# A change to a kernel

A Trainium2 kernel in raw Bass. Each change is traced through the code before it is run; then its result is given, and at the end why.

## The inputs

From the reference program:

~~~python
kernel_name = 'mk_gnn_ffn_d2_gnn_r16_41ebc5'
~~~

The reference program's inputs, by name, type and shape:

~~~text
x: float32 [6250, 256]
src: int32 [100000]
dst: int32 [100000]
edge_weight: float32 [100000]
L0_gnn_weight_l: float32 [256, 256]
L0_gnn_bias_l: float32 [256]
L0_gnn_weight_r: float32 [256, 256]
L0_gnn_bias_r: float32 [256]
L0_ffn_Wr: float32 [256, 8]
L0_ffn_br: float32 [8]
L0_ffn_W1: float32 [8, 256, 256]
L0_ffn_b1: float32 [8, 256]
L0_ffn_g1: float32 [8, 256]
L0_ffn_be1: float32 [8, 256]
L0_ffn_m1: float32 [8, 256]
L0_ffn_v1: float32 [8, 256]
L0_ffn_W2: float32 [8, 256, 256]
L0_ffn_b2: float32 [8, 256]
L0_ffn_g2: float32 [8, 256]
L0_ffn_be2: float32 [8, 256]
L0_ffn_m2: float32 [8, 256]
L0_ffn_v2: float32 [8, 256]
L0_ffn_Wo: float32 [8, 256, 256]
L0_ffn_bo: float32 [8, 256]
L1_gnn_weight: float32 [256, 256]
L1_gnn_bias: float32 [256]
L1_ffn_router_w: float32 [32, 256]
L1_ffn_router_b: float32 [32]
L1_ffn_W1: float32 [32, 256, 64]
L1_ffn_b1: float32 [32, 64]
L1_ffn_W2: float32 [32, 64, 256]
L1_ffn_b2: float32 [32, 256]
~~~

## The kernel

This version passes the check below. Parts that the changes do not touch are left out, as marked.

~~~python
from contextlib import ExitStack, contextmanager
import numpy as np
import concourse.bass as bass
from concourse import mybir
F32 = mybir.dt.float32
F32R = mybir.dt.float32r
BF16 = mybir.dt.bfloat16
I32 = mybir.dt.int32
U32 = mybir.dt.uint32
ALU = mybir.AluOpType
ACT = mybir.ActivationFunctionType
AX = mybir.AxisListType
P = 128
N_NODES = 6250
D = 256
F = D // P
# ... lines 17 to 21 left out
GT = 7
# ... lines 23 to 44 left out
def build(nc, x, src, dst, wgt, wl, wr, bl, br, gw, gbr, w1, b1, g1, be1, m1, v1,
          w2, b2, g2, be2, m2, v2, wo, bo, lw, lb, rw, rb, mw1, mb1, mw2, mb2, out):
    ctx = ExitStack()
    with ctx:
# ... lines 49 to 51 left out
        def sem(name):
            if lent[0]:
                return lent[0].pop(0)
            return ctx.enter_context(nc.semaphore(name))
        @contextmanager
        def borrowed(handles):
            lent[0] = list(handles)
            yield
            lent[0] = None
# ... lines 61 to 63 left out
        ident = sb("ident", [P, P])
# ... lines 65 to 73 left out
        bank = [ctx.enter_context(nc.psum_tensor(f"bank{i}", [P, 512], F32)) for i in range(8)]
        acc = sb("acc", [P, GT, D])
        part = sb("part", [P, GT, D])
        xn = sb("xn", [P, GT, D])
# ... lines 78 to 88 left out
        class LN:
            def __init__(s, n):
# ... lines 91 to 95 left out
                s.xn = sem(f"{n}_xn")
                s.tr = sem(f"{n}_tr")
                s.xt = sem(f"{n}_xt")
# ... lines 99 to 109 left out
        def ln_newton(dve, g, s):
# ... lines 111 to 121 left out
            dve.wait_ge(s.tr, g * GT)
        def ln_normalise(s, acc, xn, tiles):
            for k in tiles:
                nc.vector.tensor_scalar(xn[:, k, :], acc[:, k, :], mv[:, k, 0:1], rstd[:, k:k + 1],
                                        ALU.subtract, ALU.mult).then_inc(s.xn, 1)
        def ln_vector(dve, g, s, acc=acc, xn=xn):
# ... lines 128 to 130 left out
            ln_normalise(s, acc, xn, range(GT))
        def ln_root(act, g, s):
            act.wait_ge(s.var, g + 1)
            act.wait_ge(s.xn, g * GT)
            nc.scalar.activation(rstd[:, :], ve[:, :], ACT.Sqrt).then_inc(s.sd, 1)
        def ln_transpose(pe, g, s, xn=xn):
            for k in range(GT):
                pe.wait_ge(s.xn, g * GT + k + 1)
                pe.wait_ge(s.xt, g * GT + (k - 1 if k >= 2 else 0))
                for f in range(F):
                    last = nc.tensor.transpose(bank[k % 2][:, f * P:(f + 1) * P],
                                               xn[:, k, f * P:(f + 1) * P], ident[:, :])
                last.then_inc(s.tr, 1)
        def transposed(k):
            return bank[k % 2][:, 0:D].rearrange("p (f t) -> p f t", f=F)
        with ExitStack() as c1:
            def sb1(name, shape, dt=F32):
                return c1.enter_context(nc.sbuf_tensor(name, shape, dt))
            s_const = sem("s_const")
            s_zero = sem("s_zero")
            s_ezero = sem("s_ezero")
            s_eload = sem("s_eload")
            s_econv = sem("s_econv")
            s_etr = sem("s_etr")
            s_ecol = sem("s_ecol")
            s_w1 = sem("s_w1")
            s_bsum = sem("s_bsum")
            s_xin = [sem(f"s_xin{b}") for b in range(2)]
            s_mm = sem("s_mm")
            s_hcopy = sem("s_hcopy")
            s_hst = sem("s_hst")
            s_add1 = sem("s_add1")
            s_add2 = sem("s_add2")
            s_bst = sem("s_bst")
            s_idx = sem("s_idx")
            s_win = sem("s_win")
            s_winb = sem("s_winb")
            s_far = sem("s_far")
            s_farsum = sem("s_farsum")
            ln1 = LN("ln1")
            with ExitStack() as cc, nc.Block() as block:
                erow_i = sb1("erow_i", [TR, 3, GT, P], I32)
# ... lines 173 to 179 stand in the diff
                xb = (acc, part)
                idx_p = sb1("idx_p", [P, 1], I32)
                iota_i = sb1("iota_i", [P, SPAN], I32)
                rel_n = sb1("rel_n", [P, EDGE_TILES])
                node_i = sb1("node_i", [P, EDGE_TILES], I32)
                win_f = sb1("win_f", [1, EGROUPS])
                ones = sb1("ones", [P, P])
                far = sb1("far", [P, EDGE_TILES])
                far_n = sb1("far_n", [P, 3])
                outside = sb1("outside", [P, EDGE_TILES])
                far_all = sb1("far_all", [P, 1])
                @block.gpsimd
                def _(pool):
                    nc.gpsimd.memset(ident[:, :], 0.0).then_inc(s_idx, 1)
                    nc.gpsimd.memset(lower[:, :], 1.0).then_inc(s_idx, 1)
                    pool.wait_ge(s_idx, 2)
                    nc.gpsimd.affine_select(out=ident[:, :], in_=ident[:, :], compare_op=ALU.not_equal,
                                            fill=1.0, base=0, pattern=[[-1, P]],
                                            channel_multiplier=1).then_inc(s_const, 1)
                    nc.gpsimd.affine_select(out=lower[:, :], in_=lower[:, :], compare_op=ALU.is_gt,
                                            fill=0.0, base=0, pattern=[[-1, P]],
                                            channel_multiplier=1).then_inc(s_const, 1)
                    nc.gpsimd.iota(idx_p[:, :], pattern=[[0, 1]], base=ROWS,
                                   channel_multiplier=1).then_inc(s_const, 1)
                    nc.gpsimd.iota(iota_i[:, :], pattern=[[1, SPAN]], base=0,
                                   channel_multiplier=0).then_inc(s_const, 1)
                    first = node_i[:, :].rearrange("p (t j) -> p t j", t=NTILES)
                    nc.gpsimd.iota(first[:, :, 0:REACH], pattern=[[P, NTILES], [0, REACH]], base=-P,
                                   channel_multiplier=0).then_inc(s_const, 1)
                    nc.gpsimd.iota(first[:, :, REACH:], pattern=[[P, NTILES], [0, EDGE_TILES // NTILES - REACH]],
                                   base=0, channel_multiplier=0).then_inc(s_const, 1)
# ... lines 211 to 213 left out
                def _(sp):
                    for n, a in enumerate((src, dst, wgt)):
                        to = erow_i[:, n] if n < 2 else erow_i[:, n].bitcast(F32)
                        sp.dma_start(to, a.rearrange("(j r p) -> r j p", r=TR, p=P)).then_inc(s_eload, 16)
                    sp.dma_start(win_i[:, :], dst.rearrange("(g e) -> e g", e=U * P)[0:1, :],
                                 allow_slow_non_contiguous=True).then_inc(s_win, 16)
                    sp.dma_start(wlr[:, :, 0, :], wl.rearrange("(f p) d -> p f d", p=P)).then_inc(s_w1, 16)
                    sp.dma_start(wlr[:, :, 1, :], wr.rearrange("(f p) d -> p f d", p=P)).then_inc(s_w1, 16)
                    sp.dma_start(biases[:, 0, :], bl.partition_broadcast(P)).then_inc(s_w1, 16)
                    sp.dma_start(biases[:, 1, :], br.partition_broadcast(P)).then_inc(s_w1, 16)
                    sp.dma_start(xb[0][:, :, :], node_rows(x, 0)).then_inc(s_xin[0], 16)
                    def group(g, b, last=False):
                        if not last:
                            wait_apart(sp, s_add1, g * GT)
                            sp.dma_start(xb[1 - b][:, :, :], node_rows(x, g + 1)).then_inc(s_xin[1 - b], 16)
                        wait_apart(sp, s_hcopy, g * GT + GT)
                        sp.dma_start(node_rows(h_tab[0], g), hbuf[:, :, :]).then_inc(s_hst, 16)
                        wait_apart(sp, s_add2, g + 1)
                        sp.dma_start(node_rows(acc_tab[0][0], g), base[:, :, :]).then_inc(s_bst, 16)
                    with sp.Fori(0, GROUPS // 2) as i:
                        group(i * 2, 0)
                        group(i * 2 + 1, 1)
                    group(GROUPS - 1, 0, last=True)
                    sp.wait_ge(s_hst, 16 * GROUPS)
                    sp.wait_ge(s_bst, 16 * GROUPS)
                    sp.wait_ge(s_ezero, 16 * (5 * (TABLES[0] - 1) + 2))
                @block.scalar
                def _(act):
                    act.wait_ge(s_zero, 1)
                    act.dma_start(acc_tab[0][0][ROWS:TABLE_ROWS, :], zeros[:, 0:D]).then_inc(s_ezero, 16)
                    for u in range(1, TABLES[0]):
                        flat = acc_tab[0][u].rearrange("(p r) d -> p (r d)", p=P)
                        for c in range(5):
                            act.dma_start(flat[:, c * 2560:(c + 1) * 2560], zeros[:, :]).then_inc(s_ezero, 16)
                    act.dma_start(h_tab[0][ROWS:H_ROWS, :], zeros[0:SPAN, 0:D]).then_inc(s_ezero, 16)
                    for n, col in enumerate((src_f, dst_f, wgt_f)):
                        for j in range(GT):
                            act.wait_ge(s_etr, n * GT + j + 1)
                            nc.scalar.activation(col[:, j * TR:(j + 1) * TR],
                                                 bank[(n * GT + j) % 2][:, 0:TR], ACT.Copy).then_inc(s_ecol, 1)
                    def group(g, last=False):
# ... lines 255 to 269 stand in the diff
                    group(GROUPS - 1, last=True)
                @block.tensor
                def _(pe):
                    pe.wait_ge(s_const, 1)
                    for n in range(3):
                        for j in range(GT):
                            i = n * GT + j
                            if n < 2:
                                pe.wait_ge(s_econv, n + 1)
                                rows = erow_f[:, n, j, :]
                            else:
                                pe.wait_ge(s_eload, 48)
                                rows = erow_i[:, 2, j, :].bitcast(F32)
                            if i >= 2:
                                pe.wait_ge(s_ecol, i - 1)
                            nc.tensor.transpose(bank[i % 2][:, 0:TR], rows,
                                                ident[0:TR, 0:TR]).then_inc(s_etr, 1)
                    pe.wait_ge(s_const, 7)
                    pe.wait_ge(s_winb, 2)
                    nc.tensor.matmul(bank[7][:, 0:EGROUPS], ones[0:1, :], win_f[:, :],
                                     start=True, stop=True).then_inc(s_winb, 1)
                    pe.wait_ge(s_far, 9)
# ... lines 292 to 310 stand in the diff
                    dve.wait_ge(s_const, 6)
                    nc.vector.tensor_copy(dump_row[:, :], idx_p[:, :])
                    nc.vector.tensor_copy(iota_w[:, :], iota_i[:, :])
                    nc.vector.tensor_copy(rel_n[:, :], node_i[:, :]).then_inc(s_bsum, 1)
                    dve.wait_ge(s_win, 16)
                    nc.vector.tensor_copy(win_f[:, :], win_i[:, :]).then_inc(s_winb, 2)
                    dve.wait_ge(s_eload, 48)
                    for n in range(2):
                        nc.vector.tensor_copy(erow_f[:, n], erow_i[:, n]).then_inc(s_econv, 1)
                    dve.wait_ge(s_winb, 3)
                    dve.wait_ge(s_ecol, 2 * GT)
                    nc.vector.tensor_tensor(rel_f[:, :].rearrange("p (g u) -> p g u", u=U),
                                            dst_f[:, :].rearrange("p (g u) -> p g u", u=U),
                                            bank[7][:, 0:EGROUPS].unsqueeze(2).broadcast_to([P, EGROUPS, U]),
                                            ALU.subtract).then_inc(s_far, 1)
                    dve.wait_ge(s_far, 1)
                    nc.vector.tensor_scalar(far[:, :], rel_f[:, :], float(SPAN), None, ALU.is_ge).then_inc(s_far, 1)
                    dve.wait_ge(s_far, 2)
                    nc.vector.scalar_tensor_tensor(far[:, :], rel_f[:, :], 0.0, far[:, :], ALU.is_lt, ALU.add,
                                                   accum_out=far_n[:, 0:1]).then_inc(s_far, 1)
                    dve.wait_ge(s_bsum, 1)
                    nc.vector.tensor_tensor(rel_n[:, :], dst_f[:, :], rel_n[:, :], ALU.subtract).then_inc(s_far, 1)
                    dve.wait_ge(s_far, 4)
                    nc.vector.tensor_scalar(outside[:, :], rel_n[:, :], float(2 * P), None, ALU.is_ge).then_inc(s_far, 1)
                    dve.wait_ge(s_far, 5)
                    nc.vector.scalar_tensor_tensor(outside[:, :], rel_n[:, :], 0.0, outside[:, :], ALU.is_lt, ALU.add,
                                                   accum_out=far_n[:, 1:2]).then_inc(s_far, 1)
                    dve.wait_ge(s_far, 6)
                    def between(a):
                        return a[:, :].rearrange("p (t j) -> p t j", t=NTILES)[:, :, REACH:-REACH]
                    nc.vector.tensor_scalar(between(outside), between(rel_n), float(P), None, ALU.is_ge).then_inc(s_far, 1)
                    dve.wait_ge(s_far, 7)
                    nc.vector.tensor_reduce(far_n[:, 2:3], between(outside), AX.XY, ALU.add).then_inc(s_far, 1)
                    dve.wait_ge(s_far, 8)
                    nc.vector.tensor_reduce(far_all[:, :], far_n[:, :], AX.X, ALU.add).then_inc(s_far, 1)
                    dve.wait_ge(s_far, 9)
                    dve.wait_ge(s_farsum, 1)
                    nc.vector.tensor_scalar(apart[:, :], bank[6][0:1, 0:1], 1.0, None, ALU.min).then_inc(s_far, 1)
                    dve.wait_ge(s_w1, 64)
# ... lines 350 to 355 stand in the diff
                        ln_variance(dve, g, ln1)
# ... lines 357 to 369 stand in the diff
                                                biases[:, 0, :].unsqueeze(1).broadcast_to([P, GT, D]),
                                                ALU.add).then_inc(s_add2, 1)
                    scales(0, 0, 0)
                    with dve.Fori(0, GROUPS // 2) as i:
                        group(i * 2, 0, i)
                        group(i * 2 + 1, 1, i + 1)
                    group(GROUPS - 1, 0, None, last=True)
        def edge_block(layer, gather_f, scatter_f, scatter_rows):
            n = f"e{layer}"
            s_row = [sem(f"{n}_row{b}") for b in range(2)]
            s_weights = sem(f"{n}_weights")
            s_count = sem(f"{n}_count")
            s_stage = sem(f"{n}_stage")
            s_gather = [[sem(f"{n}_gather{b}{u}") for u in range(U)] for b in range(2)]
            s_sum = sem(f"{n}_sum")
            s_copy = sem(f"{n}_copy")
            s_scatter = [sem(f"{n}_scatter{u}") for u in range(U)]
            s_zero = sem(f"{n}_zero")
            s_clear = sem(f"{n}_clear")
            with ExitStack() as c2, nc.Block() as block:
                def sb2(name, shape, dt=F32):
                    return c2.enter_context(nc.sbuf_tensor(f"{n}_{name}", shape, dt))
                zeros = sb2("zeros", [P, 2560])
                row = [sb2(f"row{b}", [P, U * P], I32) for b in range(2)]
                wmat = sb2("wmat", [P, 2, U, P])
                junk = sb2("junk", [P, U, P])
                count = sb2("count", [P, 2, U])
                t_idx = sb2("t_idx", [P, U])
                gidx = [sb2(f"gidx{b}", [P, U], I32) for b in range(2)]
                sidx = [sb2(f"sidx{b}", [P, U], I32) for b in range(2)]
                got = sb2("got", [P, 2, U, D])
# ... lines 401 to 517 left out
                def _(act):
                    with act.If(act.value_load(apart[:, :], min_val=0, max_val=1) == 1):
                        def body(i):
                            for b in range(2):
                                g = i * 2 + b
                                for u in range(U):
# ... lines 524 to 526 left out
                                    nc.scalar.activation(summed[:, b, u, :], bank[b * U + u][:, 0:D],
                                                         ACT.Copy).then_inc(s_copy, 1)
                        pairs_of(act, body)
        pair0 = [sem(f"pair0_{j}") for j in range(25)]
        with borrowed(pair0), ExitStack() as c2, nc.Block() as block:
# ... lines 532 to 665 left out
            def _(act):
                with act.If(act.value_load(apart[:, :], min_val=0, max_val=1) == 0):
                    def mix_copy(g, b):
                        act.wait_ge(s_mix, g + 1)
                        nc.scalar.activation(mix[b][:, :], bank[b][0:SPAN, :], ACT.Copy).then_inc(s_mixc, 1)
                    def sum_copy(g, b, early=False):
                        for u in range(U):
# ... lines 673 to 675 left out
                            nc.scalar.activation(summed[:, b, u, :], bank[2 + u][:, 0:D], ACT.Copy).then_inc(s_copy, 1)
# ... lines 677 to 689 left out
        with borrowed(pair0):
# ... lines 691 to 711 left out
        with ExitStack() as c3, nc.Block() as block:
# ... lines 713 to 730 left out
            s_xlo = sem("f_xlo")
            s_mm = [sem(f"f_mm{i}") for i in range(3)]
# ... lines 733 to 824 left out
            def _(act):
                act.wait_ge(s_bn, 1)
                nc.scalar.activation(scl[:, :, :, :], bnt[:, :, :, :], ACT.Sqrt).then_inc(s_bnroot, 1)
                for i in range(NPIECE):
                    act.wait_ge(s_wraw[i % 3], i // 3 * 16 + 16)
                    nc.scalar.activation(whi[i // EXPERTS0][:, i % EXPERTS0], raw[i % 3], ACT.Copy).then_inc(s_whi, 1)
                act.wait_ge(s_bn, 10)
                def operand(g):
                    act.wait_ge(s_xlo, g * GT)
                    for k in range(GT):
                        act.wait_ge(ln3.tr, g * GT + k + 1)
                        nc.scalar.activation(xraw[:, :, k * P:(k + 1) * P], transposed(k), ACT.Copy).then_inc(ln3.xt, 1)
                def upper_parts(g):
                    act.wait_ge(s_mm[0], g * (NS * F))
                    for k in range(GT):
                        act.wait_ge(ln3.xt, g * GT + k + 1)
                        nc.scalar.activation(xhi[:, :, k * P:(k + 1) * P], xraw[:, :, k * P:(k + 1) * P],
                                             ACT.Copy).then_inc(s_xhi, 1)
# ... lines 843 to 845 left out
                def gates(g):
                    for k in range(GT):
                        act.wait_ge(s_gtr, g * GT + k + 1)
                        act.wait_ge(s_gbo, g * GT)
                        nc.scalar.activation(gateT[:, k * P:(k + 1) * P], bank[k % 2][0:EXPERTS0, 0:P],
                                             ACT.Copy).then_inc(s_gt, 1)
                def group(g, last):
                    def relus(l, j):
                        si, e = STEPS[j]
                        n = SUBS[si][1] * P
                        for m in range(F):
                            act.wait_ge(s_mm[l], g * (NS * F) + j * F + m + 1)
# ... lines 858 to 863 left out
                        if l == 0:
                            if j >= 2:
                                act.wait_ge(s_mm[1], g * (NS * F) + (j - 1) * F)
                        else:
                            if j:
                                act.wait_ge(s_mm[2], g * OUTS + tiles_before(j))
                        nc.scalar.activation(hhi[l][j % (2 - l)][:, :, 0:n], rl[:, l, :, 0:n], ACT.Copy).then_inc(s_hi[l], 1)
# ... lines 871 to 885 left out
                    for k in range(GT):
                        act.wait_ge(ln4.tr, g * GT + k + 1)
                        nc.scalar.activation(x4[:, :, k * P:(k + 1) * P], transposed(k), ACT.Copy).then_inc(ln4.xt, 1)
# ... lines 889 to 892 left out
                    for k in range(GT):
                        act.wait_ge(s_hmm, g * GT + k + 1)
                        nc.scalar.activation(part[:, k, :], bank[2 + k % 2][:, 0:D], ACT.Copy).then_inc(s_hcopy, 1)
# ... lines 896 to 903 left out
            def _(pe):
                pe.wait_ge(s_small, 16 * 15)
                pe.wait_ge(s_wlo, NPIECE)
                def head(g, n):
                    ln_transpose(pe, g, ln3, xn)
                    pe.wait_ge(ln3.xt, g * GT + GT)
# ... lines 910 to 916 left out
                def gate_products(g):
                    for k in range(GT):
# ... lines 919 to 923 left out
                        nc.tensor.transpose(bank[k % 2][0:EXPERTS0, 0:P], gate[:, k, :], ident[:, :]).then_inc(s_gtr, 1)
# ... lines 925 to 930 left out
                def group(g, last_group):
                    pe.wait_ge(s_hcopy, g * GT)
                    pe.wait_ge(s_xhi, g * GT + GT)
                    pe.wait_ge(s_xlo, g * GT + GT)
                    def layer(l, j):
# ... lines 936 to 944 left out
                        for m in range(F):
# ... lines 946 to 951 left out
                            last.then_inc(s_mm[l], 1)
                    def output(j):
# ... lines 954 to 957 left out
                        for k in range(w):
# ... lines 959 to 967 left out
                            last.then_inc(s_mm[2], 1)
# ... lines 969 to 979 left out
                    ln_transpose(pe, g, ln4, xn4)
                    for k in range(GT):
                        pe.wait_ge(ln4.xt, g * GT + k + 1)
# ... lines 983 to 993 left out
            def _(dve):
# ... lines 995 to 997 left out
                steps = [
# ... lines 999 to 1004 left out
                    lambda: nc.vector.tensor_tensor(shf[:, :, :, :], bnp[:, :, 0], bnp[:, :, 3], ALU.subtract),
# ... lines 1006 to 1011 left out
                for i in range(NPIECE):
                    dve.wait_ge(s_whi, i + 1)
                    nc.vector.tensor_tensor(wlo[i // EXPERTS0][:, i % EXPERTS0], raw[i % 3],
                                            whi[i // EXPERTS0][:, i % EXPERTS0].bitcast(F32),
                                            ALU.subtract).then_inc(s_wlo, 1)
# ... lines 1017 to 1023 left out
                def logits(g):
                    dve.wait_ge(s_glog, g + 1)
                    base = g * 7
# ... lines 1027 to 1029 left out
                    dve.wait_ge(s_gate, base + 1)
                    nc.vector.tensor_reduce(gm[:, :], glog[:, :, :], AX.X, ALU.max).then_inc(s_gate, 1)
                    dve.wait_ge(s_gate, base + 2)
                    nc.vector.tensor_tensor(glog[:, :, :], glog[:, :, :],
                                            gm[:, :].unsqueeze(2).broadcast_to([P, GT, EXPERTS0]),
                                            ALU.subtract).then_inc(s_gate, 1)
                def lower_parts(g):
                    for k in range(GT):
                        dve.wait_ge(s_xhi, g * GT + k + 1)
                        nc.vector.tensor_tensor(xlo[:, :, k * P:(k + 1) * P], xraw[:, :, k * P:(k + 1) * P],
                                                xhi[:, :, k * P:(k + 1) * P].bitcast(F32), ALU.subtract).then_inc(s_xlo, 1)
                def gates(g):
                    base = g * 7
                    dve.wait_ge(s_gexp, g + 1)
                    nc.vector.tensor_reduce(gm[:, :], gate[:, :, :], AX.X, ALU.add).then_inc(s_gate, 1)
                    dve.wait_ge(s_gate, base + 4)
                    nc.vector.reciprocal(gm[:, :], gm[:, :]).then_inc(s_gate, 1)
                    dve.wait_ge(s_gate, base + 5)
# ... lines 1048 to 1050 left out
                    dve.wait_ge(s_gate, base + 6)
# ... lines 1052 to 1060 left out
                def group(g, last):
                    def lower_half(l, j):
                        n = SUBS[STEPS[j][0]][1] * P
                        dve.wait_ge(s_hi[l], g * NS + j + 1)
                        nc.vector.tensor_tensor(hlo[l][j % (2 - l)][:, :, 0:n], rl[:, l, :, 0:n],
                                                hhi[l][j % (2 - l)][:, :, 0:n].bitcast(F32),
                                                ALU.subtract).then_inc(s_lo[l], 1)
                    def add_out(j):
                        si, e = STEPS[j]
                        k0, w = SUBS[si]
                        for k in range(w):
                            i = tiles_before(j) + k
                            dve.wait_ge(s_mm[2], g * OUTS + i + 1)
# ... lines 1074 to 1078 left out
                    for j in range(NS + 2):
# ... lines 1080 to 1089 left out
                        if not last:
                            if j == AHEAD:
                                dve.wait_ge(ln4.xn, g * GT)
                                dve.wait_ge(tb3.used, (g + 1) * (N - 1) + N - 1)
                                ln_stats(g + 1, ln3, pre)
                            if j == AHEAD + 1:
                                ln_variance(dve, g + 1, ln3)
                            if j == AHEAD + 3:
                                ln_newton(dve, g + 1, ln3)
                                ln_normalise(ln3, pre, xn, range(0, 2))
                            if j == AHEAD + 4:
                                ln_normalise(ln3, pre, xn, range(2, 5))
                            if j == AHEAD + 5:
                                ln_normalise(ln3, pre, xn, range(5, GT))
                    if not last:
                        dve.wait_ge(ln3.xn, (g + 2) * GT)
                    dve.wait_ge(s_out, g * OUTS + OUTS)
                    dve.wait_ge(s_lo[1], g * NS + NS)
                    ln_vector(dve, g, ln4, acc, xn4)
                    dve.wait_ge(ln4.xn, g * GT + GT)
                    nc.vector.tensor_tensor(acc[:, :, :], acc[:, :, :],
                                            lbs[:, :].unsqueeze(1).broadcast_to([P, GT, D]), ALU.add).then_inc(s_base, 1)
                    if not last:
                        logits(g + 1)
                        lower_parts(g + 1)
                        gates(g + 1)
                dve.wait_ge(tb3.used, N - 1)
                ln_vector(dve, 0, ln3, pre, xn)
                logits(0)
                lower_parts(0)
                gates(0)
# ... lines 1121 to 1127 stand in the diff
            s_got = [sem(f"n1_got{r}") for r in range(RING)]
            s_gidx = sem("n1_gidx")
            s_msg = sem("n1_msg")
            s_hi = sem("n1_hi")
            s_lo = sem("n1_lo")
            s_hot = sem("n1_hot")
            s_prod = sem("n1_prod")
            s_accin = sem("n1_accin")
            s_sum = sem("n1_sum")
            s_stats = sem("n1_stats")
            s_aggr = sem("n1_aggr")
            s_var = sem("n1_var")
            s_sd = sem("n1_sd")
            s_newton = sem("n1_newton")
            s_xn = sem("n1_xn")
            s_tr = sem("n1_tr")
            s_xt = sem("n1_xt")
            s_xsplit = sem("n1_xsplit")
            s_log = sem("n1_log")
            s_pick = sem("n1_pick")
            s_oh = sem("n1_oh")
            s_ohtr = sem("n1_ohtr")
            s_oht = sem("n1_oht")
            s_wt = sem("n1_wt")
            s_wup = sem("n1_wup")
            s_wsplit = sem("n1_wsplit")
            s_sel = sem("n1_sel")
            s_selc = sem("n1_selc")
            s_h = sem("n1_h")
            s_r = sem("n1_r")
            s_used = sem("n1_used")
            s_y = sem("n1_y")
# ... lines 1160 to 1178 left out
            xnt = sb4("n1_xnt", [P, 2, F, P])
# ... lines 1180 to 1199 left out
            PIECES = ((0, GT * P, acc), (GT * P, GT * P, part), (2 * GT * P, EXPERTS1 * HID1 - 2 * GT * P, xn))
# ... lines 1201 to 1229 left out
            def _(pool):
                with pool.If(pool.value_load(apart[:, :], min_val=0, max_val=1) == 0):
                    nc.gpsimd.iota(iota_i[:, :], pattern=[[1, 2 * P]], base=0, channel_multiplier=0).then_inc(s_node, 1)
                    first = node_i[:, :].rearrange("p (t j) -> p t j", t=NTILES)
                    nc.gpsimd.iota(first[:, :, 0:REACH], pattern=[[P, NTILES], [0, REACH]], base=-P,
                                   channel_multiplier=0).then_inc(s_node, 1)
                    nc.gpsimd.iota(first[:, :, REACH:], pattern=[[P, NTILES], [0, EDGE_TILES // NTILES - REACH]],
                                   base=0, channel_multiplier=0).then_inc(s_node, 1)
                    pool.wait_ge(s_gidx, 1)
                    for s in range(EGROUPS):
                        if s == RING:
                            nc.gpsimd.iota(io_i[:, :], pattern=[[1, EXPERTS1]], base=0, channel_multiplier=0).then_inc(s_sel, 1)
# ... lines 1242 to 1244 left out
                            nc.gpsimd.affine_select(out=v, in_=v, compare_op=ALU.not_equal, fill=0.0, base=0,
# ... lines 1246 to 1281 left out
            def _(act):
                with act.If(act.value_load(apart[:, :], min_val=0, max_val=1) == 0):
                    def messages(s):
                        act.wait_ge(s_got[s % RING], (s // RING + 1) * (16 * U))
                        for u in range(U):
                            c = s * U + u
                            last = nc.scalar.activation(got[:, s % RING, u, :], got[:, s % RING, u, :], ACT.Copy,
# ... lines 1289 to 1293 left out
                        nc.scalar.activation(mhi[:, s % 2, :, :], got[:, s % RING, :, :], ACT.Copy).then_inc(s_hi, 1)
                    messages(0)
                    for s in range(SLOTS):
# ... lines 1297 to 1312 left out
                        if t is not None:
# ... lines 1314 to 1319 left out
                            nc.scalar.activation(xnt[:, t % 2, :, :], turned, ACT.Copy).then_inc(s_xt, 1)
                            if t >= 2 * GS:
                                act.wait_ge(s_h, (t // GS - 1) * PAIRS)
                            nc.scalar.activation(xnh[:, b, :, at:at + P], turned, ACT.Copy).then_inc(s_xt, 1)
                        t = tile_at(s, AT_MASK)
                        if t is not None:
# ... lines 1326 to 1329 left out
                            nc.scalar.activation(ohT[:, b, at:at + P], bank[3][0:EXPERTS1, P:2 * P], ACT.Copy)
                            nc.scalar.activation(ohTb[:, b, at:at + P], bank[3][0:EXPERTS1, P:2 * P],
                                                 ACT.Copy).then_inc(s_oht, 1)
                        if s in WEIGHT_SLOTS:
# ... lines 1334 to 1336 left out
                            nc.scalar.activation(w1h[:, :, at:at + n], raw(i), ACT.Copy).then_inc(s_wup, 1)
            @block.tensor
            def _(pe):
                with pe.If(pe.value_load(apart[:, :], min_val=0, max_val=1) == 0):
# ... lines 1341 to 1354 left out
                    def hidden(n):
# ... lines 1356 to 1362 left out
                        to = bank[n % 2][:, 0:w]
                        for f in range(F):
                            hi_w, lo_w = w1h[:, f, q * P:(q + 1) * P], w1l[:, f, q * P:(q + 1) * P]
                            hi_x, lo_x = xnh[:, g % 2, f, 0:w], xnl[:, g % 2, f, 0:w]
                            nc.tensor.matmul(to, hi_w, hi_x, start=(f == 0), stop=False)
                            nc.tensor.matmul(to, hi_w, lo_x, start=False, stop=False)
                            nc.tensor.matmul(to, lo_w, hi_x, start=False, stop=False)
                        nc.tensor.matmul(to, sel[:, q * P:(q + 1) * P], ohTb[:, g % 2, 0:w],
# ... lines 1371 to 1383 left out
                    for s in range(SLOTS):
# ... lines 1385 to 1387 left out
                        if t is not None:
                            pe.wait_ge(s_xn, t + 1)
                            pe.wait_ge(s_xt, 2 * t)
                            for f in range(F):
                                last = nc.tensor.transpose(bank[2][:, f * P:(f + 1) * P],
                                                           xnr[:, t % 2, f * P:(f + 1) * P], ident[:, :])
                            last.then_inc(s_tr, 1)
                        t = tile_at(s, AT_LOG)
                        if t is not None:
# ... lines 1397 to 1399 left out
                            for f in range(F):
                                last = nc.tensor.matmul(bank[3][:, 0:EXPERTS1], xnt[:, t % 2, f, :], rws[:, f, :],
# ... lines 1402 to 1404 left out
                        if t is not None:
                            pe.wait_ge(s_oh, t + 1)
                            nc.tensor.transpose(bank[3][0:EXPERTS1, P:2 * P], oh[:, t % 2, :], ident[:, :]).then_inc(s_ohtr, 1)
                        n = step_at(s)
                        if n is not None:
                            if n == 0:
                                pe.wait_ge(s_selc, 2)
                                pe.wait_ge(s_wsplit, 3)
# ... lines 1413 to 1417 left out
            def _(dve):
                with dve.If(dve.value_load(apart[:, :], min_val=0, max_val=1) == 0):
# ... lines 1420 to 1422 left out
                    nc.vector.tensor_tensor(rel_n[:, :], dst_f[:, :], node_i[:, :], ALU.subtract).then_inc(s_node, 1)
                    dve.wait_ge(s_node, 5)
                    def messages(s):
# ... lines 1426 to 1432 left out
                        nc.vector.tensor_tensor(mlo[:, s % 2, :, :], got[:, s % RING, :, :],
                                                mhi[:, s % 2, :, :].bitcast(F32), ALU.subtract).then_inc(s_lo, 1)
                    messages(0)
                    for s in range(SLOTS):
# ... lines 1437 to 1457 left out
                        if t is not None:
# ... lines 1459 to 1472 left out
                            nc.vector.tensor_scalar(xnr[:, t % 2, :], row(t), mean[:, t, 0:1], r,
                                                    ALU.subtract, ALU.mult).then_inc(s_xn, 1)
                        t = tile_at(s, AT_LOG)
                        if t is not None:
                            b, at = group_slot(t)
                            dve.wait_ge(s_xt, 2 * t + 2)
                            if t >= 2 * GS:
                                dve.wait_ge(s_h, (t // GS - 1) * PAIRS)
                            nc.vector.tensor_tensor(xnl[:, b, :, at:at + P], xnt[:, t % 2, :, :],
                                                    xnh[:, b, :, at:at + P].bitcast(F32), ALU.subtract).then_inc(s_xsplit, 1)
                        t = tile_at(s, AT_PICK)
                        if t is not None:
                            if t == 0:
                                dve.wait_ge(s_sel, 3)
                                nc.vector.tensor_copy(sel[:, :], sel_f[:, :]).then_inc(s_selc, 1)
                                nc.vector.tensor_copy(io_f[:, :], io_i[:, :]).then_inc(s_selc, 1)
                                dve.wait_ge(s_selc, 2)
                            dve.wait_ge(s_wt, 128)
                            dve.wait_ge(s_log, t + 1)
                            nc.vector.tensor_tensor(lg[:, :], bank[3][:, 0:EXPERTS1], rbs[:, :], ALU.add).then_inc(s_pick, 1)
                            wait_apart(dve, s_pick, t * 4 + 1)
                            nc.vector.max(mx[:, :], lg[:, :]).then_inc(s_pick, 1)
                            wait_apart(dve, s_pick, t * 4 + 2)
                            nc.vector.max_index(mi[:, :], mx[:, :], lg[:, :]).then_inc(s_pick, 1)
                            dve.wait_ge(s_pick, t * 4 + 3)
                            nc.vector.tensor_copy(mf[:, :], mi[:, 0:1]).then_inc(s_pick, 1)
                            dve.wait_ge(s_pick, t * 4 + 4)
                            if t >= 2:
                                dve.wait_ge(s_ohtr, t - 1)
                            nc.vector.tensor_scalar(oh[:, t % 2, :], io_f[:, :], mf[:, 0:1], None,
                                                    ALU.is_equal).then_inc(s_oh, 1)
                        if s in WEIGHT_SLOTS:
                            i = WEIGHT_SLOTS.index(s)
                            at, n, _ = PIECES[i]
# ... lines 1507 to 1513 stand in the diff
            def sb5(name, shape, dt=F32):
                return c5.enter_context(nc.sbuf_tensor(name, shape, dt))
            ln5 = LN("ln5")
            tb5 = Tables("m")
            s_wt = sem("m_wt")
            s_sel = sem("m_sel")
            s_selc = sem("m_selc")
            s_log = sem("m_log")
            s_lg = sem("m_lg")
            s_mx = sem("m_mx")
            s_mi = sem("m_mi")
            s_mf = sem("m_mf")
            s_oh = sem("m_oh")
            s_ohtr = sem("m_ohtr")
            s_oht = sem("m_oht")
            s_h = sem("m_h")
            s_m = sem("m_m")
            s_r = sem("m_r")
            s_hm = sem("m_hm")
            s_used = sem("m_used")
            s_y = sem("m_y")
            s_st = sem("m_st")
            w1s = sb5("w1s", [P, F, EXPERTS1 * HID1])
            w2s = sb5("w2s", [P, PAIRS, D])
            b1s = sb5("b1s", [P, PAIRS])
            b2s = sb5("b2s", [EXPERTS1, D])
            b2u = sb5("b2u", [EXPERTS1, D])
            rws = sb5("rws", [P, F, EXPERTS1])
            rbs = sb5("rbs", [P, EXPERTS1])
            io_i = sb5("io_i", [P, EXPERTS1], I32)
            io_f = sb5("io_f", [P, EXPERTS1])
            sel_f = sb5("sel_f", [EXPERTS1, PAIRS * P])
            sel = sb5("sel", [EXPERTS1, PAIRS * P], BF16)
            xnt = sb5("xnt5", [P, F, GT * P])
# ... lines 1548 to 1560 left out
            def _(pool):
                with pool.If(pool.value_load(apart[:, :], min_val=0, max_val=1) == 1):
                    nc.gpsimd.iota(io_i[:, :], pattern=[[1, EXPERTS1]], base=0, channel_multiplier=0).then_inc(s_sel, 1)
# ... lines 1564 to 1566 left out
                    nc.gpsimd.affine_select(out=v, in_=v, compare_op=ALU.not_equal, fill=1.0, base=0,
# ... lines 1568 to 1585 left out
            def _(act):
                with act.If(act.value_load(apart[:, :], min_val=0, max_val=1) == 1):
                    act.wait_ge(s_wt, 96)
                    with act.Fori(0, GROUPS) as g:
                        ln_root(act, g, ln5)
                        act.wait_ge(s_h, g * NS5)
                        for k in range(GT):
                            act.wait_ge(ln5.tr, g * GT + k + 1)
                            nc.scalar.activation(xnt[:, :, k * P:(k + 1) * P], transposed(k), ACT.Copy).then_inc(ln5.xt, 1)
                        act.wait_ge(s_used, g * NS5)
                        for k in range(GT):
                            act.wait_ge(s_ohtr, g * GT + k + 1)
                            nc.scalar.activation(ohT[:, k * P:(k + 1) * P], bank[k % 2][0:EXPERTS1, 0:P],
                                                 ACT.Copy)
                            nc.scalar.activation(ohTb[:, k * P:(k + 1) * P], bank[k % 2][0:EXPERTS1, 0:P],
                                                 ACT.Copy).then_inc(s_oht, 1)
# ... lines 1602 to 1609 left out
            def _(pe):
                with pe.If(pe.value_load(apart[:, :], min_val=0, max_val=1) == 1):
                    pe.wait_ge(s_wt, 96)
                    pe.wait_ge(s_selc, 2)
                    with pe.Fori(0, GROUPS) as g:
                        pe.wait_ge(s_r, g * NS5)
                        ln_transpose(pe, g, ln5)
                        pe.wait_ge(s_hm, g * NS5)
                        for k in range(GT):
                            pe.wait_ge(ln5.xt, g * GT + k + 1)
                            for f in range(F):
                                last = nc.tensor.matmul(bank[2][:, k * EXPERTS1:(k + 1) * EXPERTS1],
                                                        xnt[:, f, k * P:(k + 1) * P], rws[:, f, :],
                                                        start=(f == 0), stop=(f == F - 1))
                        last.then_inc(s_log, 1)
                        for k in range(GT):
# ... lines 1626 to 1628 left out
                            nc.tensor.transpose(bank[k % 2][0:EXPERTS1, 0:P], oh[:, k, :], ident[:, :]).then_inc(s_ohtr, 1)
                        pe.wait_ge(s_oht, g * GT + GT)
                        def hidden(j):
# ... lines 1632 to 1636 left out
                            for f in range(F):
                                last = nc.tensor.matmul(bank[j % 2][:, 0:n], w1s[:, f, q * P:(q + 1) * P],
                                                        xnt[:, f, k0 * P:k0 * P + n], start=(f == 0), stop=(f == F - 1))
# ... lines 1640 to 1708 left out
        both.__exit__(None, None, None)
# ... lines 1710 to 1748 left out
~~~

## The check

Each version is built for the chip and then run in the instruction-level simulator with its race detector on. The run must end, and the outputs must be finite and agree with the reference within bounds. A version can fail by a data race, a semaphore race, a deadlock, NaN or inf, wrong values, a read of memory that it has not written, or a refusal by the build. The simulator fills memory that was never written with NaN and refuses most reads of bytes that still belong to an earlier tile. The race detector takes semaphore waits and drains, with what follows from them, as order. Queue order serves between TensorE's matmuls and transposes, except in the row-tile case below; on another engine it does not order a compute instruction's write after an earlier compute instruction's read, whatever the distance. It also counts as data races, when nothing orders them, two engines on one PSUM bank and 32-partition quadrant, reads included; two matmuls from different row tiles of one tiling mode into one bank and quadrant; and two Pool instructions in which different Q7 cores both read or both write the same 16 partitions, the cores being counted from each operand's start partition. A wait on an engine's compute instruction covers its earlier compute instructions. Most reads of SBUF or PSUM bytes last written under another tensor's name are refused, padding included.

## Change 1, to the kernel above

~~~diff
--- before.py
+++ after.py
@@ -173,7 +173,13 @@
                 erow_f = sb1("erow_f", [TR, 2, GT, P])
                 wlr = sb1("wlr", [P, F, 2, D])
                 biases = sb1("biases", [P, 2, D])
-                xnt = sb1("xnt", [P, F, GT * P])
+                wlr_hi = sb1("wlr_hi", [P, F, 2 * D], F32R)
+                wlr_lo = sb1("wlr_lo", [P, F, 2 * D], F32R)
+                s_wup = sem("s_wup")
+                s_wsplit = sem("s_wsplit")
+                xn_hi = sb1("xn_hi", [P, F, GT * P], F32R)
+                xn_lo = sb1("xn_lo", [P, F, GT * P], F32R)
+                s_xlo = sem("s_xlo")
                 hbuf = sb1("hbuf", [P, GT, D])
                 base = sb1("base", [P, GT, D])
                 zeros = sb1("zeros", [P, 2560])
@@ -255,15 +261,18 @@
                         for k in range(GT):
                             act.wait_ge(ln1.tr, g * GT + k + 1)
                             act.wait_ge(s_mm, g * GT)
-                            nc.scalar.activation(xnt[:, :, k * P:(k + 1) * P], transposed(k),
+                            nc.scalar.activation(xn_hi[:, :, k * P:(k + 1) * P], transposed(k),
                                                  ACT.Copy).then_inc(ln1.xt, 1)
                         if not last:
                             ln_root(act, g + 1, ln1)
                         act.wait_ge(s_hst, g * 16)
                         for k in range(GT):
                             act.wait_ge(s_mm, g * GT + k + 1)
-                            nc.scalar.activation(hbuf[:, k, :], bank[2 + k % 2][:, 0:D],
+                            nc.scalar.activation(hbuf[:, k, :], bank[2 + k % 4][:, 0:D],
                                                  ACT.Copy).then_inc(s_hcopy, 1)
+                    act.wait_ge(s_w1, 64)
+                    nc.scalar.activation(wlr_hi[:, :, :], wlr[:, :, :, :].rearrange("p f w d -> p f (w d)"),
+                                         ACT.Copy).then_inc(s_wup, 1)
                     ln_root(act, 0, ln1)
                     with act.Fori(0, GROUPS - 1) as g:
                         group(g)
@@ -292,19 +301,28 @@
                     nc.tensor.matmul(bank[6][0:1, 0:1], far_all[:, :], ones[:, 0:1],
                                      start=True, stop=True).then_inc(s_farsum, 1)
                     pe.wait_ge(s_ecol, 3 * GT)
-                    pe.wait_ge(s_w1, 64)
+                    pe.wait_ge(s_wsplit, 1)
                     with pe.Fori(0, GROUPS) as g:
-                        ln_transpose(pe, g, ln1)
+                        for k in range(GT):
+                            pe.wait_ge(ln1.xn, g * GT + k + 1)
+                            pe.wait_ge(ln1.xt, g * GT + (k - 1 if k >= 2 else 0))
+                            pe.wait_ge(s_xlo, g * GT + (k - 1 if k >= 2 else 0))
+                            for f in range(F):
+                                last = nc.tensor.transpose(bank[k % 2][:, f * P:(f + 1) * P],
+                                                           xn[:, k, f * P:(f + 1) * P], ident[:, :])
+                            last.then_inc(ln1.tr, 1)
                         for k in range(GT):
                             pe.wait_ge(ln1.xt, g * GT + k + 1)
-                            done = g * GT + (k - 1 if k >= 2 else 0)
+                            pe.wait_ge(s_xlo, g * GT + k + 1)
+                            done = g * GT + (k - 3 if k >= 4 else 0)
                             pe.wait_ge(s_hcopy, done)
                             pe.wait_ge(s_add1, done)
-                            for w in range(2):
-                                for f in range(F):
-                                    last = nc.tensor.matmul(bank[2 + 2 * w + k % 2][:, 0:D],
-                                                            xnt[:, f, k * P:(k + 1) * P], wlr[:, f, w, :],
-                                                            start=(f == 0), stop=(f == F - 1))
+                            to = bank[2 + k % 4][:, :]
+                            for f in range(F):
+                                hi_x, lo_x = xn_hi[:, f, k * P:(k + 1) * P], xn_lo[:, f, k * P:(k + 1) * P]
+                                nc.tensor.matmul(to, hi_x, wlr_hi[:, f, :], start=(f == 0), stop=False)
+                                nc.tensor.matmul(to, hi_x, wlr_lo[:, f, :], start=False, stop=False)
+                                last = nc.tensor.matmul(to, lo_x, wlr_hi[:, f, :], start=False, stop=(f == F - 1))
                             last.then_inc(s_mm, 1)
                 @block.vector
                 def _(dve):
@@ -350,6 +368,9 @@
                     nc.vector.tensor_tensor(biases[:, 0, :], biases[:, 0, :], biases[:, 1, :],
                                             ALU.add).then_inc(s_bsum, 1)
                     dve.wait_ge(s_bsum, 2)
+                    dve.wait_ge(s_wup, 1)
+                    nc.vector.tensor_tensor(wlr_lo[:, :, :], wlr[:, :, :, :].rearrange("p f w d -> p f (w d)"),
+                                            wlr_hi[:, :, :].bitcast(F32), ALU.subtract).then_inc(s_wsplit, 1)
                     def scales(g, b, visit):
                         dve.wait_ge(s_xin[b], visit * 16 + 16)
                         ln_stats(g, ln1, xb[b])
@@ -357,13 +378,19 @@
                         ln_newton(dve, g, ln1)
                     def group(g, b, next_visit, last=False):
                         ln_normalise(ln1, xb[b], xn, range(GT))
+                        dve.wait_ge(s_mm, g * GT)
+                        for k in range(GT):
+                            dve.wait_ge(ln1.xt, g * GT + k + 1)
+                            nc.vector.tensor_tensor(xn_lo[:, :, k * P:(k + 1) * P], transposed(k),
+                                                    xn_hi[:, :, k * P:(k + 1) * P].bitcast(F32),
+                                                    ALU.subtract).then_inc(s_xlo, 1)
                         if not last:
                             dve.wait_ge(ln1.xn, g * GT + GT)
                             scales(g + 1, 1 - b, next_visit)
                         dve.wait_ge(s_bst, g * 16)
                         for k in range(GT):
                             dve.wait_ge(s_mm, g * GT + k + 1)
-                            nc.vector.tensor_tensor(base[:, k, :], bank[4 + k % 2][:, 0:D], xb[b][:, k, :],
+                            nc.vector.tensor_tensor(base[:, k, :], bank[2 + k % 4][:, D:2 * D], xb[b][:, k, :],
                                                     ALU.add).then_inc(s_add1, 1)
                         dve.wait_ge(s_add1, g * GT + GT)
                         nc.vector.tensor_tensor(base[:, :, :], base[:, :, :],
@@ -1121,7 +1148,7 @@
                 with dve.Fori(0, GROUPS - 1) as g:
                     group(g, False)
                 group(GROUPS - 1, True)
-        pair1 = [sem(f"pair1_{j}") for j in range(48)]
+        pair1 = [sem(f"pair1_{j}") for j in range(45)]
         with borrowed(pair1), ExitStack() as c4, nc.Block() as block:
             def sb4(name, shape, dt=F32):
                 return c4.enter_context(nc.sbuf_tensor(name, shape, dt))
@@ -1507,7 +1534,7 @@
                             dve.wait_ge(s_wup, i + 1)
                             nc.vector.tensor_tensor(w1l[:, :, at:at + n], raw(i), w1h[:, :, at:at + n].bitcast(F32),
                                                     ALU.subtract).then_inc(s_wsplit, 1)
-        both = borrowed(pair1)
+        both = borrowed(pair1 + pair0[21:])
         both.__enter__()
         edge_block(1, src_f, dst_f, dst)
         with ExitStack() as c5, nc.Block() as block:
~~~

### Trace

1. The hunks in order.
- Hunk 1: `xnt` goes. New F32R tiles are `wlr_hi`, `wlr_lo` [128, 2, 512] and `xn_hi`, `xn_lo` [128, 2, 896]. New semaphores are `s_wup`, `s_wsplit`, `s_xlo`.
- Hunk 2 (ScalarE): the transposed copy writes `xn_hi`. The `hbuf` copy reads `bank[2 + k % 4][:, 0:D]`. A new copy `wlr` to `wlr_hi` increments `s_wup`.
- Hunk 3 (TensorE): the `s_w1` wait becomes `s_wsplit`. The transposes are inlined with an added `s_xlo` wait. Six matmuls per k go into the whole of `bank[2 + k % 4]`, and `done` becomes `k - 3` for k >= 4.
- Hunk 4 (VectorE): `wlr_lo = wlr - wlr_hi`, incrementing `s_wsplit`.
- Hunk 5 (VectorE): `xn_lo = transposed(k) - xn_hi`, incrementing `s_xlo`. The `base` add reads `bank[2 + k % 4][:, D:2 * D]`.
- Hunk 6: `pair1` shrinks from 48 to 45 semaphores.
- Hunk 7: the last borrow is `pair1 + pair0[21:]`.

2. Space and semaphore counts. SBUF per partition grows by 4096 + 4096 + 7168 + 7168 - 7168 = 15360 bytes; the total cannot be formed, as the other allocations are left out. Three semaphores are added and three removed, so the total allocated is unchanged. The `c4` block now has 45 to borrow; `RING` and part of its list are left out, so that count stays open. The last borrow holds 45 + 4 = 49 handles against 48 before. Whether `pair0[21:]` still hold counts from the pair0 blocks depends on lines left out.

3. The weight split. SP issues four DMAs on `s_w1`, 16 each. ScalarE does `act.wait_ge(s_w1, 64)`, then writes all of `wlr_hi`. VectorE has waited on `s_w1` at 64 and now does `dve.wait_ge(s_wup, 1)` before reading `wlr_hi`. TensorE's `pe.wait_ge(s_wsplit, 1)` follows both writes, so dropping its `s_w1` wait loses nothing. Could this chain cycle? VectorE reaches the split after `s_farsum`, which TensorE increments before its `s_wsplit` wait. ScalarE reaches its copy after the 21 `s_ecol` copies, which need only the earlier transposes. No cycle forms.

4. Banks 0 and 1, now read by two engines. ScalarE reads `transposed(k)` after `ln1.tr >= g*7 + k + 1` and increments `ln1.xt`. VectorE reads the same bank after `dve.wait_ge(ln1.xt, g * GT + k + 1)`, so the two reads of tile k are ordered. Could ScalarE's read for k + 2 meet VectorE's read for k? It follows transpose k + 2, which waits `s_xlo >= g*7 + k + 1`. For g = 0, k = 2 the wait is `s_xlo >= 1`, VectorE's read of tile 0 in bank 0. For k = 6 it is 5, tile 4 in bank 0. For g = 1, k = 0 and 1 it is 7, all of group 0. Every reuse is covered. VectorE has one PSUM tensor input here, and its other input is SBUF.

5. `xn_hi` and `xn_lo`. ScalarE writes `xn_hi` tile k after `s_mm >= g*7`; those matmuls each waited on `s_xlo`, so VectorE's earlier reads of `xn_hi` are finished as well. VectorE writes `xn_lo` after `dve.wait_ge(s_mm, g * GT)`. TensorE reads both after `ln1.xt` and `s_xlo` reach g*7 + k + 1. All seven column blocks are written under these names before their first read.

6. Deadlock in the group loop, g = 0. VectorE normalises seven tiles with no TensorE wait between them. Transposes 0 and 1 need `s_xlo >= 0`. ScalarE copies tile 0, VectorE subtracts, `s_xlo` becomes 1, and transpose 2 goes. This runs to k = 6. ScalarE then enters `ln_root` for group 1, waiting on `ln1.var`, which VectorE gives in `scales` after its `xn_lo` loop. Matmuls 0 to 3 need `done` = 0 only; matmul 4 needs one `s_hcopy` and one `s_add1`, both reachable. In the last group both engines skip those steps. The loop advances.

7. The accumulation. `to` is 512 fp32 columns, one bank, and the moving operand `wlr_hi[:, f, :]` is 512 wide. `start=True` stands on the first of six matmuls only, and one group is open per bank. Columns 0:256 hold the `wl` product and 256:512 the `wr` product, matching `hbuf` from 0:D and `base` from D:2D. Later blocks of the kernel form the same three-term product from hi and lo parts; their dtypes are left out. Bank reuse for k = 0..6 is 2, 3, 4, 5, 2, 3, 4. At k = 4, `done` = 1 covers both readers of k = 0. At k = 6 it is 3, covering k = 2. At g = 1, k = 0..3 it is 7. TensorE's writes are guarded.

8. The two readers of `bank[2 + k % 4]`. Before the change ScalarE read banks 2 and 3, VectorE banks 4 and 5. Now both read the same bank for the same k, on all 128 partitions. ScalarE: `act.wait_ge(s_mm, g * GT + k + 1)`, then the copy of columns 0:D, incrementing `s_hcopy`. VectorE: `dve.wait_ge(s_mm, g * GT + k + 1)`, then the add from columns D:2D, incrementing `s_add1`. Does anything order one after the other?
- ScalarE's waits before the copy for g = 0, k = 0: `ln1.tr`, `s_mm`, `ln1.var >= 2`, `ln1.xn >= 7`, `s_hst >= 0`. These cover VectorE work up to `ln_variance` of group 1, which precedes the adds. `s_mm >= 1` followed `s_add1 >= 0`, which covers no add.
- VectorE's waits before the add for g = 0, k = 0: `ln1.xt`, `ln1.xn >= 7`, the waits in `scales`, `s_bst >= 0`, `s_mm >= 1`. The lines of `ln_newton` are partly left out, but the `ln1` semaphores are not incremented by the `hbuf` copies, whose only increment is `s_hcopy`. No printed VectorE line in this block waits on `s_hcopy`. `s_mm >= 1` followed `s_hcopy >= 0`.

So both reads of bank 2 are released by `s_mm` = 1 with no order between them. The Trainium skill, page "PSUM — Partial Sum Buffer", states that a ScalarE read with a VectorE read on one bank and quadrant raises a collision, even at disjoint columns. The check counts two engines on one bank and quadrant as a data race, reads included. The same pair recurs at every k and g; in the last group neither engine has even the Sqrt link.

9. Weighing. The unordered pair of reads in step 8 rests on printed lines and holds on every schedule, since the detector goes by waits and none joins the two; it is met in the first group, at bank 2. A build refusal for space or for an exhausted `pair1` would come earlier but is not shown by the printed lines. Stale counts on `pair0[21:]` would be met only in the last blocks. The forecast is a data race on PSUM bank 2 between the `hbuf` copy and the `base` add.

Verdict before the run: it fails with a data race (chance of passing: 4 in 100).

### Result

The version failed with a data race.

~~~text
PsumBankConflict: PSUM bank conflict (core 0): DVE READ(bank2) and the earlier Activation READ(bank2) both use PSUM bank 2, partitions 0-31, and nothing orders them: the earlier instruction is Activation instruction #49 and engine DVE is only synchronized with Activation instructions through #48.
Prior Instruction I-264 : ACT Activation wait:S[s_mm]>=R[Activation_tmp_216] out=[dt.float32@hbuf_set:[[1792, 128], [1, 256]]] in=[dt.float32@bank2_set:[[512, 128], [1, 256]], 0, 1, 0] func=ActivationFunctionType.Copy  update:S[s_hcopy]++1
Current Instruction I-686 : DVE TensorTensor wait:S[s_mm]>=R[DVE_tmp_600] out=[dt.float32@base_set:[[1792, 128], [1, 256]]] in=[dt.float32@bank2_set+256:[[512, 128], [1, 256]], dt.float32@acc_set:[[1792, 128], [1, 256]]] op=AluOpType.add  update:S[s_add1]++1
~~~

## Trying a fix

Step 8 found it. The earlier read is Activation #49, I-264, the `hbuf` copy from `bank2`; the current one is DVE I-686, the `base` add from `bank2_set+256`. Both wait only on `s_mm`, and DVE is synchronized with Activation through #48 only.

~~~diff
--- before.py
+++ after.py
@@ -391,4 +391,5 @@
                         for k in range(GT):
                             dve.wait_ge(s_mm, g * GT + k + 1)
+                            dve.wait_ge(s_hcopy, g * GT + k + 1)
                             nc.vector.tensor_tensor(base[:, k, :], bank[2 + k % 4][:, D:2 * D], xb[b][:, k, :],
                                                     ALU.add).then_inc(s_add1, 1)
~~~

The add for tile k now follows the `hbuf` copy of tile k, at every k and g. A later copy from that bank already follows `s_add1` through TensorE. No cycle forms: the copy needs `s_mm`, the previous store on `s_hst` and the Sqrt, whose inputs VectorE gives in `scales` before the adds. No semaphore or space is added. The counts of the borrowed handles and the SBUF total remain the main risk. Chance of passing: 88 in 100.

The patched version passed the check.

The pass confirms that ordering the `base` add after the `hbuf` copy of the same tile ends the conflict, and that no second fault stood behind it in the simulator; the patched version was not run on a chip. The patch cures the fault. It gives up the overlap of the two reads of a tile, and the add now also follows what the copy waits for, the previous store on `s_hst` included. It keeps `to` and the four-deep reuse. The `s_mm` wait before the add is now implied by `s_hcopy`.

## Why change 1 failed

The rule, stated by the check and by the Trainium skill's page "PSUM — Partial Sum Buffer", is that two engines on one bank and quadrant conflict when nothing orders their accesses, reads and disjoint columns included. Before the change no order between the two readers was needed, since ScalarE read banks 2 and 3 and VectorE banks 4 and 5. A chip would be harmed where the reads overlap: that page reports a collision error and wrong read data (not run on a chip here).

The trace in hindsight. Step 8 decided it. One side remark is loose: step 9 speaks of a build refusal for an exhausted `pair1`, but `sem` goes on to `nc.semaphore(name)` when the lent list is empty, so exhaustion alone allocates further semaphores, and the unchanged total of step 2 holds only if the lent handles suffice. Step 8 leaned on the partly left-out `ln_newton`; the message supports it, as the synchronization ends at #48, likely the Sqrt of `ln_root`. Step 2 left space, the 45 handles of `pair1` and the counts on `pair0[21:]` open for left-out lines. The patched version adds one wait and keeps `pair1 + pair0[21:]`, the allocations and the three-term product, so its build settles the doubts about space and the 45 handles, and its pass settles the one about the counts on `pair0[21:]` for the simulator only on the paths that the run took.

To carry over. When a change merges two matmul outputs into one PSUM bank, list the engines that read that bank. If ScalarE and VectorE both read the same quadrant, check that waits order the two reads, directly or through another engine, since disjoint columns do not separate them.
